# A change to a kernel

A Trainium2 kernel in raw Bass. Each change is traced through the code before it is run; then its result is given, and at the end why.

## The inputs

From the reference program:

~~~python
kernel_name = 'mk_gnn_ffn_d1_gnn_r8_a689a7'
~~~

The reference program's inputs, by name, type and shape:

~~~text
x: float32 [6250, 256]
src: int32 [100000]
dst: int32 [100000]
edge_attr_64: float32 [100000, 64]
edge_weight: float32 [100000]
L0_gnn_Wq: float32 [256, 256]
L0_gnn_bq: float32 [256]
L0_gnn_Wk: float32 [256, 256]
L0_gnn_bk: float32 [256]
L0_gnn_Wv: float32 [256, 256]
L0_gnn_bv: float32 [256]
L0_gnn_We: float32 [64, 32]
L0_gnn_be: float32 [32]
L0_gnn_Wo: float32 [256, 256]
L0_gnn_bo: float32 [256]
L0_gnn_ln1_g: float32 [256]
L0_gnn_ln1_b: float32 [256]
L0_gnn_ln2_g: float32 [256]
L0_gnn_ln2_b: float32 [256]
L0_gnn_W1: float32 [256, 1024]
L0_gnn_b1: float32 [1024]
L0_gnn_W2: float32 [1024, 256]
L0_gnn_b2: float32 [256]
L0_gnn_alpha: float32 [1]
L0_gnn_beta: float32 [1]
L0_ffn_Wg: float32 [256, 8]
L0_ffn_bg: float32 [8]
L0_ffn_W1: float32 [8, 256, 512]
L0_ffn_b1: float32 [8, 512]
L0_ffn_W2: float32 [8, 512, 256]
L0_ffn_b2: float32 [8, 256]
~~~

## The kernel

This version passes the check below. Parts that the changes do not touch are left out, as marked.

~~~python
import concourse.bass as bass
from concourse import mybir
from contextlib import ExitStack
fp32 = mybir.dt.float32
bf16 = mybir.dt.bfloat16
i32 = mybir.dt.int32
u32 = mybir.dt.uint32
ALU = mybir.AluOpType
ACT = mybir.ActivationFunctionType
AX = mybir.AxisListType
P = 128
NODES, D, HEADS, DH = 6250, 256, 8, 32
# ... lines 13 to 17 left out
WINDOWS = 50
EDGE_TILES = (EDGES + P - 1) // P
GROUP = 16
STEPS = (EDGE_TILES + WINDOWS - 1 + GROUP - 1) // GROUP * GROUP
SCOLS = (STEPS + P - 1) // P
STEPS_UP = SCOLS * P
TABLE_WINDOWS = STEPS - EDGE_TILES + 1
CHUNKS = 16
CHUNK_STEPS = STEPS // CHUNKS
# ... lines 27 to 32 stand in the diff
def bcast(ap, shape):
    return ap.broadcast_to(shape)
class Tools:
    def __init__(self, nc, ctx):
        self.nc, self.ctx = nc, ctx
    def sb(self, name, shape, dt=fp32):
        return self.ctx.enter_context(self.nc.sbuf_tensor(name, shape, dt))
    def ps(self, name, shape, dt=fp32):
        return self.ctx.enter_context(self.nc.psum_tensor(name, shape, dt))
    def sem(self, name):
        return self.ctx.enter_context(self.nc.semaphore(name))
def setup_phase(nc, g, a):
    with ExitStack() as ctx:
        t = Tools(nc, ctx)
        last_i = t.sb("last_i", [P, EDGE_TILES], i32)
# ... lines 48 to 66 left out
        loaded, consts, chain = t.sem("su_loaded"), t.sem("su_consts"), t.sem("su_chain")
        gathered, rows_out, rows_in = t.sem("su_gathered"), t.sem("su_rows_out"), t.sem("su_rows_in")
        tiles_known, laid, turned, evac = t.sem("su_tiles"), t.sem("su_laid"), t.sem("su_turned"), t.sem("su_evac")
        keys_out, x_in, stats = t.sem("su_keys_out"), t.sem("su_x_in"), t.sem("su_stats")
        block = ctx.enter_context(nc.Block())
        @block.sync
        def _(sp):
            sp.dma_start(last_i[:], bcast(a.last_dst, [P, EDGE_TILES])).then_inc(loaded, 16)
            sp.dma_start(g.xs, a.x.rearrange("(w p) d -> p w d", p=P)).then_inc(x_in, 16)
            sp.wait_ge(tiles_known, 1)
            with nc.allow_non_contiguous_dma(reason="two rows of 896 numbers"):
                sp.dma_start(a.steps_d[0:1, :].rearrange("o (c p) -> p (o c)", p=P), tile_i[:]).then_inc(rows_out, 16)
                sp.dma_start(a.steps_d[1:2, :].rearrange("o (c p) -> p (o c)", p=P), win_i[:]).then_inc(rows_out, 16)
            sp.wait_ge(rows_out, 32)
            sp.dma_start(g.tile_row[:], a.steps_d[0:1, :]).then_inc(rows_in, 16)
            sp.dma_start(g.win_row[0:1, LEAD:], a.steps_d[1:2, :]).then_inc(rows_in, 16)
            sp.wait_ge(laid, 1)
            sp.dma_start(a.keys_d[0:1, 1:1 + STEPS_UP * P].rearrange("o (c p e) -> p (o c) e", p=P, e=P),
                         key_g[:]).then_inc(keys_out, 16)
            sp.dma_start(a.keys_d[0:1, 0:1], pad[:]).then_inc(keys_out, 16)
            sp.wait_ge(keys_out, 32)
            sp.wait_ge(rows_in, 32)
        @block.gpsimd
        def _(pool):
            nc.gpsimd.iota(iota_tile[:], [[1, EDGE_TILES]], base=0, channel_multiplier=0,
                           allow_small_or_imprecise_dtypes=True).then_inc(consts, 1)
            nc.gpsimd.iota(iota_step[:], [[P, SCOLS]], base=0, channel_multiplier=1,
                           allow_small_or_imprecise_dtypes=True).then_inc(consts, 1)
            nc.gpsimd.iota(iota_p[:], [[0, 1]], base=0, channel_multiplier=1,
                           allow_small_or_imprecise_dtypes=True).then_inc(consts, 1)
            nc.gpsimd.iota(g.iota_row[:], [[1, P]], base=0, channel_multiplier=0,
                           allow_small_or_imprecise_dtypes=True).then_inc(consts, 1)
            nc.gpsimd.memset(pad[:], -5.0).then_inc(consts, 1)
            nc.gpsimd.memset(g.ones[:], 1.0).then_inc(consts, 1)
            nc.gpsimd.memset(g.win_row[0:1, 0:LEAD], 0).then_inc(consts, 1)
            pool.wait_ge(tiles_known, 1)
            for c in range(SCOLS):
                for into, rows in ((ends_g, a.ends_rows), (ew_g, a.ew_rows)):
                    nc.gpsimd.indirect_dma_start(
                        out=into[:, c, :], out_offset=None, in_=rows,
                        in_offset=bass.IndirectOffsetOnAxis(ap=tile_i[:, c:c + 1], axis=0)).then_inc(gathered, 16)
        @block.vector
        def _(dve):
# ... lines 110 to 114 left out
            dve.wait_ge(consts, 7)
# ... lines 116 to 133 left out
            dve.wait_ge(stats, WINDOWS)
# ... lines 135 to 141 left out
            for c in range(SCOLS):
                dve.wait_ge(turned, 3 * (c + 1))
# ... lines 144 to 149 left out
        def _(pe):
            pe.wait_ge(laid, 1)
            for c in range(SCOLS):
                if c >= 2:
                    pe.wait_ge(evac, c - 1)
                for n, rows in enumerate((rel_g, srcf_g, ew_g)):
                    nc.tensor.transpose(tp[c % 2][:, n * P:(n + 1) * P], rows[:, c, :], g.ident[:]).then_inc(turned, 1)
# ... lines 157 to 169 left out
def node_phase(nc, g, a):
    HALF = WINDOWS // 2
    with ExitStack() as ctx:
# ... lines 173 to 186 left out
        w_in, chain = t.sem("na_w_in"), t.sem("na_chain")
# ... lines 188 to 190 left out
        qkv_ready, q32_ready, zeroed = t.sem("na_qkv"), t.sem("na_q32"), t.sem("na_zeroed")
        hi_ready, rest_ready, mid_ready = t.sem("na_hi"), t.sem("na_rest"), t.sem("na_mid")
        kv_out = [t.sem("na_kv_out0"), t.sem("na_kv_out1")]
        block = ctx.enter_context(nc.Block())
# ... lines 195 to 197 left out
        def _(sp):
            with nc.allow_non_contiguous_dma(reason="two short vectors"):
                sp.dma_start(g1[:], a.ln1_g.rearrange("o (c p) -> p (o c)", p=P)).then_inc(w_in, 16)
                sp.dma_start(b1[:], a.ln1_b.rearrange("o (c p) -> p (o c)", p=P)).then_inc(w_in, 16)
            sp.dma_start(wqkv[:], a.wqkv.rearrange("(c p) n -> p c n", p=P)).then_inc(w_in, 16)
            sp.dma_start(bqkv[:], bcast(a.bqkv, [P, 3 * D])).then_inc(w_in, 16)
            sp.dma_start(be[:], bcast(a.be, [P, DH])).then_inc(w_in, 16)
            with sp.Fori(0, HALF) as i:
                for u in range(2):
                    w = i * 2 + u
                    sp.wait_ge(qkv_taken, w + 3)
                    sp.dma_start(k_w[bass.ds(w, 1), :, :].rearrange("o p d -> (o p) d"),
                                 kv[:, u, 0:D]).then_inc(kv_out[u], 16)
                    sp.dma_start(v_w[bass.ds(w, 1), :, :].rearrange("o p d -> (o p) d"),
                                 kv[:, u, D:2 * D]).then_inc(kv_out[u], 16)
            for u in range(2):
                sp.wait_ge(kv_out[u], 32 * HALF + 32)
        @block.gpsimd
        def _(pool):
            for part in g.q:
                nc.gpsimd.memset(part[:, WINDOWS:, :], 0.0).then_inc(zeroed, 1)
            pool.sem_inc(q_split, 2)
            with pool.Fori(0, HALF) as i:
                for u in range(2):
                    w = i * 2 + u
                    hi, mid, lo = (part[:, bass.ds(w, 1), :].rearrange("p o d -> p (o d)") for part in g.q)
                    pool.wait_ge(hi_ready, w + 1)
                    nc.gpsimd.tensor_tensor(rest[:, u, :], q32[:, u, :], hi, ALU.subtract).then_inc(rest_ready, 1)
                    pool.wait_ge(mid_ready, w + 1)
                    nc.gpsimd.tensor_tensor(lo, rest[:, u, :], mid, ALU.subtract).then_inc(q_split, 1)
            pool.wait_ge(zeroed, 3)
        @block.vector
        def _(dve):
# ... lines 231 to 243 left out
            dve.wait_ge(stats, WINDOWS)
# ... lines 245 to 311 left out
        def _(pe):
# ... lines 313 to 331 left out
            pe.sem_inc(xn_turned, 2)
            pe.sem_inc(qkv_ready, 2)
            pe.wait_ge(w_in, 80)
# ... lines 335 to 338 left out
UNIT = 4
UNITS = STEPS // UNIT
BODY = 4
TRIPS = UNITS // BODY
LEAD = UNIT
def gather_rows(nc, pool, table, rows, rows_in, staged, stage, carried):
    with pool.Fori(0, TRIPS) as i:
        for p in range(BODY):
            pool.wait_ge(staged, i * BODY + p + 1)
            pool.sem_inc(carried, 1)
            for s in range(UNIT):
                nc.gpsimd.indirect_dma_start(
                    out=rows[:, p, s, 0:D], out_offset=None, in_=table,
                    in_offset=bass.IndirectOffsetOnAxis(ap=stage[:, p, s:s + 1], axis=0)).then_inc(rows_in[p], 16)
def rows_landed(eng, rows_in, i, p):
    eng.wait_ge(rows_in[p], i * (16 * UNIT) + 16 * UNIT)
def values_of(nc, row, engine, first, count, most):
    _, values = nc.values_load_multi_w_load_instructions(
        row[0:1, bass.ds(first, count)], engines=[engine], min_val=0, max_val=most,
        skip_runtime_bounds_check_because="each row is worked out on the chip within these bounds, whatever the data is")
    return values
def score_phase(nc, g, a):
    with ExitStack() as ctx:
        t = Tools(nc, ctx)
        k = t.sb("k_rows", [P, BODY, UNIT, D])
        stage = t.sb("k_stage", [P, BODY, UNIT], i32)
# ... lines 365 to 373 left out
        k_free, ef_free, turned = t.sem("sc_k_free"), t.sem("sc_ef_free"), t.sem("sc_turned")
# ... lines 375 to 377 left out
        staged, selected, w_in = t.sem("sc_staged"), t.sem("sc_selected"), t.sem("sc_w_in")
        block = ctx.enter_context(nc.Block())
        ef_t = a.ef_t.rearrange("(t d) e -> t d e", d=ED)
        def load_edges(eng, name, n, p, first):
            eng.wait_ge(ef_free, n + 1)
# ... lines 383 to 387 left out
        def _(sp):
            sp.dma_start(we[:], a.We).then_inc(w_in, 16)
            with sp.Fori(0, TRIPS) as i:
                for p in range(BODY):
                    load_edges(sp, mybir.EngineType.SP, i * BODY + p, p, 0)
            for c in range(CHUNKS):
                sp.dma_start(g.gap[c * HEADS:(c + 1) * HEADS, :],
                             bcast(a.keys_d[0:1, c * CHUNK:c * CHUNK + CHUNK + 1], [HEADS, CHUNK + 1])).then_inc(keys_in, 16)
            sp.wait_ge(keys_in, 16 * CHUNKS)
        @block.gpsimd
        def _(pool):
            gather_rows(nc, pool, a.k_d, k, k_in, staged, stage, g.carried)
        @block.vector
        def _(dve):
# ... lines 402 to 405 left out
            dve.sem_inc(k_free, BODY)
            dve.sem_inc(ep_used, 2)
            dve.sem_inc(q_used, 2)
            def add_edges(i, n, slot):
                rows = k[:, slot % BODY, :, :].rearrange("p s (h d) -> p s h d", d=DH)
# ... lines 411 to 413 left out
                nc.vector.tensor_tensor(rows, rows, bcast(ep, [P, UNIT, HEADS, DH]), ALU.add).then_inc(ep_used, 1)
# ... lines 415 to 419 left out
            def select_ahead(n, slot):
                dve.wait_ge(turned, n + BODY)
                select(n + 3, slot + 3)
            def sum_heads(n, slot):
                dve.wait_ge(q_used, n + 3)
                nc.vector.tensor_reduce(out=g.scores[:, bass.ds(n * UNIT, UNIT), :],
                                        in_=k[:, slot % BODY, :, :].rearrange("p s (h d) -> p s h d", d=DH),
                                        op=ALU.add, axis=AX.X).then_inc(k_free, 1)
# ... lines 428 to 446 left out
        def _(act):
            def copy_turned(n, slot):
                act.wait_ge(turned, n + 1 + BODY)
# ... lines 450 to 452 left out
            def stage_rows(n, slot):
                act.wait_ge(k_free, n + 1)
                nc.scalar.copy(stage[:, slot % BODY, :], g.src[:, bass.ds(n * UNIT, UNIT)]).then_inc(staged, 1)
# ... lines 456 to 462 left out
            act.sem_inc(turn_copied, 2)
# ... lines 464 to 471 left out
        def _(pe):
            def turn(n, slot):
# ... lines 474 to 477 left out
                last.then_inc(turned, 1)
# ... lines 479 to 502 left out
            pe.sem_inc(ef_free, BODY)
            pe.sem_inc(turned, BODY)
            pe.sem_inc(onehotT_used, 2)
            pe.wait_ge(w_in, 16)
            turn(0, 0)
            project(0, 0, 0)
            with pe.Fori(0, TRIPS - 1) as i:
                trip(i, False)
            trip(TRIPS - 1, True)
def softmax_phase(nc, g, a):
    with ExitStack() as ctx:
        t = Tools(nc, ctx)
        sT = t.sb("sT", [P, CHUNK_STEPS, P])
        fwd = g.r1[:, 0:CHUNK]
        bwd = g.r1[:, CHUNK:2 * CHUNK]
        ends = t.sb("ends", [P, 4])
        row = t.sb("row", [1, 2, P])
        enter = t.sb("enter", [1, HEADS, CHUNKS])
# ... lines 521 to 527 stand in the diff
        gap_ready, chain = t.sem("mx_gap"), t.sem("mx_chain")
        weighted, turned, taken = t.sem("mx_weighted"), t.sem("mx_turned"), t.sem("mx_taken")
        ends_ready, row_ready, shift_ready, carry_ready = (t.sem("mx_ends"), t.sem("mx_row"),
                                                           t.sem("mx_shift"), t.sem("mx_carry"))
        max_ready, exp_ready, back, back_taken = t.sem("mx_max"), t.sem("mx_exp"), t.sem("mx_back"), t.sem("mx_back_t")
        block = ctx.enter_context(nc.Block())
        sT_flat = sT[:, :, :].rearrange("p j e -> p (j e)")
        gap = g.gap
        by_chunk = g.scores[:, :, :].rearrange("p (c j) h -> p c j h", j=CHUNK_STEPS)
        in_turn = g.r1[:, 0:CHUNK].rearrange("p (j c h) -> p j c h", c=CHUNKS, h=HEADS)
# ... lines 538 to 550 stand in the diff
            def link(ins):
                count[0] += 1
                ins.then_inc(chain, 1)
                dve.wait_ge(chain, count[0])
            ew = g.ew[:, 0:STEPS].rearrange("p (c j) -> p c j", j=CHUNK_STEPS)[:, :, :, None]
            for c in range(CHUNKS):
                nc.vector.tensor_tensor(in_turn[:, :, c, :], by_chunk[:, c, :, :],
                                        bcast(ew[:, c, :, :], [P, CHUNK_STEPS, HEADS]), ALU.mult).then_inc(weighted, 1)
            link(nc.vector.tensor_tensor(bwd[:], gap[:, 1:], gap[:, 0:CHUNK], ALU.not_equal))
            link(nc.vector.tensor_scalar(gap[:, 0:CHUNK], bwd[:], -BIG, None, ALU.mult))
            for b in range(BATCHES):
                dve.wait_ge(turned, b + 1)
                nc.vector.tensor_copy(sT_flat[:, b * 512:(b + 1) * 512], tps[b % 2][:]).then_inc(taken, 1)
            dve.wait_ge(taken, BATCHES)
            def sweep(turn, gaps, data, out, last, step):
                def way(ap):
                    return ap[:, ::step] if step < 0 else ap
                link(nc.vector.tensor_tensor_scan(way(out), way(gaps), way(data), -BIG, ALU.add, ALU.max))
                link(nc.vector.tensor_copy(ends[:, 0:1], out[:, last:last + 1]))
                nc.vector.tensor_reduce(out=ends[:, 1:2], in_=gaps, op=ALU.min, axis=AX.X).then_inc(ends_ready, 1)
# ... lines 571 to 601 left out
        def _(act):
            act.wait_ge(ends_ready, 1)
            act.dma_start(gap[0:P - HEADS, CHUNK:CHUNK + 1], gap[HEADS:P, 0:1]).then_inc(gap_ready, 16)
            for b in range(BATCHES):
                if b == 0:
                    act.wait_ge(max_ready, 1)
                nc.scalar.activation(sT_flat[:, b * 512:(b + 1) * 512], sT_flat[:, b * 512:(b + 1) * 512],
                                     ACT.Exp).then_inc(exp_ready, 1)
        @block.tensor
        def _(pe):
            pe.wait_ge(weighted, CHUNKS)
            for b in range(BATCHES):
# ... lines 614 to 617 left out
                last.then_inc(turned, 1)
# ... lines 619 to 632 left out
def gather_phase(nc, g, a):
    with ExitStack() as ctx:
        t = Tools(nc, ctx)
        v = t.sb("v_rows", [P, BODY, UNIT, ACC])
        stage = t.sb("v_stage", [P, BODY, UNIT], i32)
# ... lines 638 to 640 left out
        staged, selected, weighted = t.sem("ag_staged"), t.sem("ag_selected"), t.sem("ag_weighted")
        zeroed, exp_in = t.sem("ag_zeroed"), t.sem("ag_exp_in")
        PARTS = UNIT - 1
        HALF_UNIT = UNIT // 2
        summed, added, part_added = t.sem("ag_summed"), t.sem("ag_added"), t.sem("ag_part")
        block = ctx.enter_context(nc.Block())
        @block.gpsimd
        def _(pool):
            gather_rows(nc, pool, a.v_d, v, v_in, staged, stage, g.carried)
        @block.scalar
        def _(act):
            with act.Fori(0, TRIPS) as i:
                for p in range(BODY):
                    n = i * BODY + p
                    act.wait_ge(summed, n + 2)
                    nc.scalar.copy(stage[:, p, :], g.src[:, bass.ds(n * UNIT, UNIT)]).then_inc(staged, 1)
                    nc.scalar.copy(v[:, p, :, D:ACC], g.scores[:, bass.ds(n * UNIT, UNIT), :]).then_inc(exp_in, 1)
        @block.vector
        def _(dve):
# ... lines 660 to 663 left out
            def weigh(n, p, half):
                steps = slice(half * HALF_UNIT, (half + 1) * HALF_UNIT)
                rows = v[:, p, steps, 0:D].rearrange("p s (h d) -> p s h d", d=DH)
                ex = g.scores[:, bass.ds(n * UNIT + half * HALF_UNIT, HALF_UNIT), :][:, :, :, None]
                nc.vector.tensor_tensor(rows, rows, bcast(ex, [P, HALF_UNIT, HEADS, DH]), ALU.mult).then_inc(weighted, 1)
            def add(n, slot, s, win):
                into = g.acc[:, bass.ds(win, 1), :].rearrange("p o c -> p (o c)")
                if s:
                    dve.wait_ge(part_added, n * PARTS + 4 * PARTS + s)
                else:
                    dve.wait_ge(added, n + 2)
                return nc.vector.tensor_tensor(into, into, sum_ps[slot % 2][s][:, 0:ACC],
                                               ALU.add).then_inc(added if s == PARTS else part_added, 1)
            nc.vector.memset(g.acc[:], 0.0).then_inc(zeroed, 1)
            for s in range(UNIT):
                nc.vector.memset(sum_ps[1][s][:, 0:ACC], 0.0).then_inc(zeroed, 1)
            dve.sem_inc(added, 1)
            dve.sem_inc(selected, 2)
            dve.sem_inc(part_added, 3 * PARTS)
            dve.wait_ge(zeroed, 1 + UNIT)
# ... lines 684 to 703 left out
            dve.wait_ge(added, UNITS + 2)
        @block.tensor
        def _(pe):
            pe.sem_inc(summed, 1 + BODY)
            with pe.Fori(0, TRIPS) as i:
                for p in range(BODY):
                    n = i * BODY + p
                    pe.wait_ge(selected, n + 3)
                    pe.wait_ge(exp_in, n + 1)
                    pe.wait_ge(added, n + 1)
                    for s in range(UNIT):
                        if s % HALF_UNIT == 0:
                            pe.wait_ge(weighted, n * 2 + s // HALF_UNIT + 1)
                        last = nc.tensor.matmul(sum_ps[p % 2][s][:, 0:ACC], onehot[:, p % 2, s, :], v[:, p, s, :],
                                                start=True, stop=True)
                    last.then_inc(summed, 1)
def attention_out_phase(nc, g, a):
    PAIRS_W = WINDOWS // 2
    with ExitStack() as ctx:
# ... lines 723 to 732 left out
        w_in, x_in = t.sem("ao_w_in"), [t.sem("ao_x_in0"), t.sem("ao_x_in1")]
        chain, attn_ready, turned, attnT_ready = t.sem("ao_chain"), t.sem("ao_attn"), t.sem("ao_turned"), t.sem("ao_attnT")
# ... lines 735 to 737 left out
        block = ctx.enter_context(nc.Block())
# ... lines 739 to 747 left out
        def _(sp):
            def load(n, u, i, more):
                sp.wait_ge(h0_ready, n + 1)
                sp.dma_start(xs[:, u, :, :], x_w[:, bass.ds(n * 2, 2), :]).then_inc(x_in[u], 16)
            sp.dma_start(wo[:], a.Wo.rearrange("(c p) n -> p c n", p=P)).then_inc(w_in, 16)
            sp.dma_start(bo[:, 0, :], a.bo).then_inc(w_in, 16)
            sp.dma_start(alpha[:], bcast(a.alpha, [P, 1])).then_inc(w_in, 16)
            sp.sem_inc(h0_ready, 2)
            w1, w2, b1, b2, beta, gain, bias = g.ffn_weights
            sp.dma_start(w1[:], a.W1.rearrange("(c p) n -> p c n", p=P)).then_inc(ffn_in, 16)
            sp.dma_start(w2[:], a.W2.rearrange("(c p) n -> p c n", p=P)).then_inc(ffn_in, 16)
            with nc.allow_non_contiguous_dma(reason="short vectors"):
                for into, vector in ((b1, a.b1), (gain, a.ln2_g), (bias, a.ln2_b)):
                    sp.dma_start(into[:], vector.rearrange("o (c p) -> p (o c)", p=P)).then_inc(ffn_in, 16)
            sp.dma_start(b2[:], bcast(a.b2, [P, D])).then_inc(ffn_in, 16)
            sp.dma_start(beta[:], bcast(a.beta, [P, 1])).then_inc(ffn_in, 16)
            pairs(sp, load, 0)
            sp.wait_ge(ffn_in, 112)
        @block.vector
        def _(dve):
# ... lines 768 to 778 left out
            def finish(n, u, i, more):
                if more:
                    dve.wait_ge(turned, n + 1)
# ... lines 782 to 787 left out
                for s in range(2):
                    nc.vector.bn_stats(st[:, bass.ds(n * 2 + s, 1), :], g.acc[:, bass.ds(n * 2 + s, 1), 0:D]).then_inc(stats, 1)
            dve.sem_inc(x1_ready, 2)
            dve.wait_ge(w_in, 48)
# ... lines 792 to 796 left out
            dve.wait_ge(stats, WINDOWS)
# ... lines 798 to 802 left out
        def _(act):
            def take_turned(n, u):
                act.wait_ge(turned, n + 1)
                nc.scalar.copy(attnT[:, u, :, :].rearrange("p s d -> p (s d)"), tp[u][:]).then_inc(attnT_ready, 1)
# ... lines 807 to 821 left out
        def _(pe):
            def turn(n, u):
# ... lines 824 to 828 left out
                last.then_inc(turned, 1)
# ... lines 830 to 840 left out
            pe.wait_ge(w_in, 48)
# ... lines 842 to 847 left out
def ffn_phase(nc, g, a):
# ... lines 849 to 851 left out
    with ExitStack() as ctx:
# ... lines 853 to 864 left out
        chain, xn_ready, turned, xT_ready = t.sem("ff_chain"), t.sem("ff_xn"), t.sem("ff_turned"), t.sem("ff_xT")
        h_ready, h_act, y_ready = t.sem("ff_h"), t.sem("ff_h_act"), t.sem("ff_y")
        part_ready, x2_ready, y_done, stats = t.sem("ff_part"), t.sem("ff_x2"), t.sem("ff_ydone"), t.sem("ff_stats")
        var_ready, root_ready, mv_ready = t.sem("ff_var"), t.sem("ff_root"), t.sem("ff_mv")
        block = ctx.enter_context(nc.Block())
        x_w = a.x.rearrange("(w p) d -> p w d", p=P)
        @block.sync
        def _(sp):
            sp.sem_inc(y_done, 1)
            with sp.Fori(0, HALF) as i:
                sp.wait_ge(y_done, i + 1)
                sp.dma_start(xs[:], x_w[:, bass.ds(i * 2, 2), :]).then_inc(x_in, 16)
        @block.vector
        def _(dve):
# ... lines 879 to 889 left out
            def gain(n):
                dve.wait_ge(turned, n + 1)
# ... lines 892 to 895 left out
            def trip(i, last_trip):
                if not last_trip:
                    dve.wait_ge(turned, i + 1)
                    norm(i + 1)
                    gain(i + 1)
                for s in range(2):
                    dve.wait_ge(y_ready, i * 2 + s + 3)
# ... lines 903 to 910 left out
                for s in range(2):
                    nc.vector.bn_stats(st[:, bass.ds(i * 2 + s, 1), :], g.acc[:, bass.ds(i * 2 + s, 1), 0:D]).then_inc(stats, 1)
            dve.sem_inc(part_ready, 2)
# ... lines 914 to 918 left out
            dve.wait_ge(stats, WINDOWS)
# ... lines 920 to 924 left out
        def _(act):
            act.sem_inc(h_act, HR)
            with act.Fori(0, HALF) as i:
                act.wait_ge(y_ready, i * 2 + 2)
                for f in range(FC):
                    act.wait_ge(h_ready, i * FC + f + 1)
                    nc.scalar.activation(hT[:, f, :], h_ps[f % HR][:, 0:2 * P], ACT.Gelu,
                                         bias=b1[:, f:f + 1]).then_inc(h_act, 1)
            act.wait_ge(var_ready, 1)
            nc.scalar.activation(tmp[:, 2, :], tmp[:, 2, :], ACT.Sqrt).then_inc(root_ready, 1)
        @block.tensor
        def _(pe):
            def turn(n):
# ... lines 938 to 942 left out
                last.then_inc(turned, 1)
            def trip(i, last_trip):
# ... lines 945 to 954 left out
                for s in range(2):
# ... lines 956 to 960 left out
                    last.then_inc(y_ready, 1)
            pe.sem_inc(y_ready, 2)
# ... lines 963 to 966 left out
def route_phase(nc, g, a):
    W = TOKEN_WINDOWS
    SLOTS_W = 2 * W
    HALF_E = EXPERTS // 2
    RING = 4
    with ExitStack() as ctx:
        t = Tools(nc, ctx)
# ... lines 974 to 976 left out
        gs = t.sb("gs", [P, WINDOWS, EXPERTS])
        best, chosen = t.sb("best", [P, W]), t.sb("chosen", [P, W])
        work = t.sb("work", [P, W, EXPERTS])
        hot = t.sb("hot", [P, EXPERTS, W, 2])
# ... lines 981 to 983 left out
        before = t.sb("before", [P, P])
        iota_p = t.sb("iota_p_r", [P, 1])
        ends, starts, pairs, pair_ends = (t.sb(name, [P, EXPERTS]) for name in ("ends_r", "starts_r", "pairs_r", "pair_ends"))
# ... lines 987 to 998 stand in the diff
        placed, row_ready = t.sem("rt_placed"), t.sem("rt_row")
        sent = [t.sem(f"rt_sent{r}") for r in range(RING)]
        block = ctx.enter_context(nc.Block())
        @block.sync
        def _(sp):
            sp.dma_start(wg[:], a.Wg.rearrange("(c p) n -> p c n", p=P)).then_inc(w_in, 16)
            sp.dma_start(bg[:], bcast(a.bg, [P, EXPERTS])).then_inc(w_in, 16)
            sp.dma_start(g.w1[:].rearrange("p e (c n) -> p (e c) n", c=KC),
                         a.E1.rearrange("e (c p) n -> p (e c) n", p=P)).then_inc(weights_in, 16)
            sp.dma_start(g.w2[:].rearrange("p e c n -> p (e c) n"),
                         a.E2.rearrange("e (c p) n -> p (e c) n", p=P)).then_inc(weights_in, 16)
# ... lines 1010 to 1021 stand in the diff
                pool.sem_inc(g.carried, 1)
                for k in range(2):
                    nc.gpsimd.indirect_dma_start(
                        out=a.slots_d, out_offset=bass.IndirectOffsetOnAxis(ap=stage[:, r, k:k + 1], axis=0),
                        in_=rows[:, r, :], in_offset=None).then_inc(sent[r], 16)
            with pool.Fori(0, W // RING) as i:
                for r in range(RING):
                    send(i * RING + r, r)
            for w in range(W // RING * RING, W):
                send(w, w % RING)
            for r in range(RING):
                pool.wait_ge(sent[r], 32 * len(range(r, W, RING)))
        @block.scalar
        def _(act):
            def norm_pair(n, u):
                act.wait_ge(turned, n + 1)
                for s in range(2):
                    w = n * 2 + s
                    last = nc.scalar.activation(xn[:, u, s:s + 1, :], g.acc[:, bass.ds(w, 1), 0:D], ACT.Identity,
                                                bias=g.mv2[:, 1, bass.ds(w, 1)], scale=g.mv2[:, 0, bass.ds(w, 1)])
                last.then_inc(xn_ready, 1)
            act.sem_inc(turned, 2)
            with act.Fori(0, WINDOWS // 4) as i:
                for u in range(2):
                    norm_pair(i * 2 + u, u)
# ... lines 1047 to 1054 stand in the diff
            with act.Fori(0, W // RING - 1) as i:
                for r in range(RING):
                    act.wait_ge(sent[r], i * 32 + 32)
                    norm_row(i * RING + r + RING, r)
            for w in range(W // RING * RING, W):
# ... lines 1060 to 1062 left out
        def _(dve):
# ... lines 1064 to 1068 left out
            def take_xT(n, u):
                dve.wait_ge(turned, n + 3)
# ... lines 1071 to 1076 left out
            dve.sem_inc(xT_ready, 2)
            dve.sem_inc(gs_ready, 2)
            take_xT(0, 0)
            with dve.Fori(0, WINDOWS // 4) as i:
                for u in range(2):
                    take_xT(i * 2 + u + 1, 1 - u)
                    take_gates(i * 2 + u, u)
# ... lines 1084 to 1090 stand in the diff
            experts = bcast(g.iota_row[:, None, 0:EXPERTS], by_expert)
            link(nc.vector.tensor_tensor(scores, scores, bcast(bg[:, None, :], by_expert), ALU.add))
            for k in range(2):
                link(nc.vector.tensor_reduce(out=best[:], in_=scores, op=ALU.max, axis=AX.X))
                link(nc.vector.tensor_tensor(work[:], scores, bcast(best[:, :, None], by_expert), ALU.is_equal))
                link(nc.vector.scalar_tensor_tensor(work[:], work[:], -float(EXPERTS), experts, ALU.mult, ALU.add))
                link(nc.vector.tensor_reduce(out=chosen[:], in_=work[:], op=ALU.min, axis=AX.X))
                link(nc.vector.scalar_tensor_tensor(work[:], experts, -float(EXPERTS), bcast(chosen[:, :, None], by_expert),
# ... lines 1099 to 1126 left out
            nc.vector.tensor_copy(g.place[:], place[:]).then_inc(placed, 1)
# ... lines 1128 to 1134 left out
        def _(pe):
            def turn(n, u):
# ... lines 1137 to 1142 left out
                last.then_inc(turned, 1)
# ... lines 1144 to 1151 left out
            pe.sem_inc(gate_ready, 2)
            pe.wait_ge(w_in, 32)
            turn(0, 0)
            with pe.Fori(0, WINDOWS // 4) as i:
# ... lines 1156 to 1158 left out
            gates(WINDOWS // 2 - 1, 0)
# ... lines 1160 to 1165 left out
def expert_phase(nc, g, a):
    HC = EH // P
    RING = 4
# ... lines 1169 to 1175 stand in the diff
        res = t.sb("res_m", [P, 2, 2, D])
        tp = [t.ps(f"tp_m{u}", [P, 512]) for u in range(2)]
        h_ps = [t.ps(f"h_ps_m{f}", [P, 512]) for f in range(HC)]
# ... lines 1179 to 1238 stand in the diff
                expert = expert_of(mybir.EngineType.Activation, n)
                act.wait_ge(y_ready, n + 1)
                for f in range(HC):
                    act.wait_ge(h_ready, (n + 2) * HC + f + 1)
                    nc.scalar.activation(hT[:, u, f, :], h_ps[f][:, 0:2 * P], ACT.Gelu,
                                         bias=g.b1[:, bass.ds(expert, 1), f]).then_inc(h_act, 1)
            act.sem_inc(h_act, HC)
            with act.Fori(0, PAIRS // 2) as i:
                for u in range(2):
                    hidden(i * 2 + u, u)
            for n in range(PAIRS // 2 * 2, PAIRS):
                hidden(n, n % 2)
        @block.tensor
        def _(pe):
            def turn(n, r, trip):
# ... lines 1254 to 1259 left out
                last.then_inc(turned, 1)
# ... lines 1261 to 1268 left out
            def down(n, u):
                expert = expert_of(mybir.EngineType.PE, n)
                pe.wait_ge(h_act, n * HC + 2 * HC)
                pe.wait_ge(res_ready, n + 1)
                for s in range(2):
                    for f in range(HC):
                        last = nc.tensor.matmul(y_ps[u][:, s * D:(s + 1) * D], hT[:, u, f, s * P:(s + 1) * P],
                                                g.w2[:, bass.ds(expert, 1), f, :].rearrange("p o d -> p (o d)"),
                                                start=(f == 0), stop=(f == HC - 1))
                last.then_inc(y_ready, 1)
            pe.sem_inc(y_ready, 2)
            pe.sem_inc(h_ready, 2 * HC)
# ... lines 1281 to 1283 left out
            with pe.Fori(0, (PAIRS - 2) // RING) as i:
# ... lines 1285 to 1289 left out
            for n in range((PAIRS - 2) // RING * RING, PAIRS):
                if n + 1 <= LAST:
                    up(n + 1, (n + 1) % 2)
# ... lines 1293 to 1354 stand in the diff
        g = Places()
        g.carried = t.sem("carried")
        g.ident = t.sb("ident", [P, P])
        g.iota_row = t.sb("iota_row", [P, P])
        g.ones = t.sb("ones", [1, P])
        g.mv0, g.mv1, g.mv2 = (t.sb(f"mv{n}", [P, 2, WINDOWS]) for n in range(3))
        g.r1 = t.sb("r1", [P, TABLE_WINDOWS * ACC])
        g.acc = g.r1[:, :].rearrange("p (w c) -> p w c", c=ACC)
        halves = g.r1[:, :].bitcast(bf16)
        q_size = TABLE_WINDOWS * D
        with ExitStack() as edge_ctx:
            t = Tools(nc, edge_ctx)
            g.rel = t.sb("rel", [P, STEPS_UP])
            g.ew = t.sb("ew", [P, STEPS_UP])
            g.src = t.sb("src", [P, STEPS_UP], i32)
# ... lines 1370 to 1378 left out
            with ExitStack() as q_ctx:
                q_lo = Tools(nc, q_ctx).sb("q_lo", [P, TABLE_WINDOWS, D], bf16)
# ... lines 1381 to 1386 left out
        t = Tools(nc, ctx)
        with ExitStack() as ffn_ctx:
            g.ffn_weights = ffn_weights(Tools(nc, ffn_ctx))
            attention_out_phase(nc, g, a)
            ffn_phase(nc, g, a)
        g.place = t.sb("place", [P, 2 * TOKEN_WINDOWS], i32)
        g.expert_row = t.sb("expert_row", [1, PAIRS], i32)
        g.w1 = t.sb("expert_w1", [P, EXPERTS, KC * EH])
        g.w2 = t.sb("expert_w2", [P, EXPERTS, EH // P, D])
# ... lines 1396 to 1402 stand in the diff
    import numpy as np
    import concourse.bacc as bacc
    from concourse.bass_utils import run_bass_kernel_spmd
    def get(name):
        return np.ascontiguousarray(inputs[name])
    def padded(rows, n, fill=0):
        out = np.full((n,) + rows.shape[1:], fill, rows.dtype)
        out[:rows.shape[0]] = rows
        return out
    n_edges = EDGE_TILES * P
    dst = padded(get("dst"), n_edges, WINDOWS * P - 1).reshape(EDGE_TILES, P)
    ef = padded(get("edge_attr_64"), n_edges).reshape(EDGE_TILES, P, ED)
    row = lambda name: get("L0_" + name).reshape(1, -1)
    arrays = {
        "x": padded(get("x"), WINDOWS * P),
        "ends_rows": np.concatenate([dst, padded(get("src"), n_edges).reshape(EDGE_TILES, P)], axis=1),
# ... lines 1419 to 1421 left out
        "wqkv": np.concatenate([get("L0_gnn_W" + c) for c in "qkv"], axis=1),
        "bqkv": np.concatenate([row("gnn_b" + c) for c in "qkv"], axis=1),
# ... lines 1424 to 1428 left out
        "E2": get("L0_ffn_W2"), "eb2": row("ffn_b2"),
    }
    nc = bacc.Bacc("TRN2", target_bir_lowering=False, num_devices=1)
# ... lines 1432 to 1442 stand in the diff
    result = run_bass_kernel_spmd(nc, [{"in_" + name: array for name, array in arrays.items()}], core_ids=[0])
    return np.ascontiguousarray(result.results[0]["out"][:NODES])
~~~

## The check

Each version is built for the chip and then run in the instruction-level simulator with its race detector on. The run must end, and the outputs must be finite and agree with the reference within bounds. A version can fail by a data race, a semaphore race, a deadlock, NaN or inf, wrong values, a read of memory that it has not written, or a refusal by the build. The simulator fills memory that was never written with NaN and refuses most reads of bytes that still belong to an earlier tile. The race detector takes semaphore waits and drains, with what follows from them, as order. Queue order serves between TensorE's matmuls and transposes, except in the row-tile case below; on another engine it does not order a compute instruction's write after an earlier compute instruction's read, whatever the distance. It also counts as data races, when nothing orders them, two engines on one PSUM bank and 32-partition quadrant, reads included; two matmuls from different row tiles of one tiling mode into one bank and quadrant; and two Pool instructions in which different Q7 cores both read or both write the same 16 partitions, the cores being counted from each operand's start partition. A wait on an engine's compute instruction covers its earlier compute instructions. Most reads of SBUF or PSUM bytes last written under another tensor's name are refused, padding included.

## Change 1, to the kernel above

~~~diff
--- before.py
+++ after.py
@@ -27,6 +27,7 @@
 CHUNK = CHUNK_STEPS * P
 ACC = D + HEADS
 TOKEN_WINDOWS = (NODES + P - 1) // P
+OUT_WINDOWS = TOKEN_WINDOWS + 2
 PAIRS = (2 * TOKEN_WINDOWS * P + EXPERTS * (2 * P - 1)) // (2 * P)
 BIG = 1e30
 TINY = 1e-30
@@ -521,7 +522,7 @@
         swept = t.sb("swept", [1, HEADS, CHUNKS])
         shifted = t.sb("shifted", [1, P])
         carry = t.sb("carry", [P, 2])
-        zeros = t.sb("zeros", [P, D])
+        zeros = t.sb("zeros", [P, 2, D + 1])
         tps = [t.ps(f"mx_ps{u}", [P, 512]) for u in range(2)]
         row_ps = t.ps("row_ps", [P, 512])
         zeroed, slots_cleared = t.sem("mx_zeroed"), t.sem("mx_cleared")
@@ -538,13 +539,17 @@
         BATCHES = CHUNK_STEPS // 4
         @block.gpsimd
         def _(pool):
-            nc.gpsimd.memset(zeros[:], 0.0).then_inc(zeroed, 1)
+            nc.gpsimd.memset(zeros[:, :, 0:D], 0.0).then_inc(zeroed, 1)
+            for s in range(2):
+                nc.gpsimd.iota(zeros[:, s, D:D + 1].bitcast(i32), [[0, 1]], base=(TOKEN_WINDOWS + s) * P,
+                               channel_multiplier=1).then_inc(zeroed, 1)
         @block.sync
         def _(sp):
-            sp.wait_ge(zeroed, 1)
-            sp.dma_start(a.slots_d.rearrange("(b p) d -> p b d", p=P),
-                         bcast(zeros[:, None, :], [P, 2 * PAIRS, D])).then_inc(slots_cleared, 16)
-            sp.wait_ge(slots_cleared, 16)
+            sp.wait_ge(zeroed, 3)
+            for s in range(2):
+                sp.dma_start(a.slots_d.rearrange("(n s p) d -> p n s d", s=2, p=P)[:, :, s, :],
+                             bcast(zeros[:, s:s + 1, :], [P, PAIRS, D + 1])).then_inc(slots_cleared, 16)
+            sp.wait_ge(slots_cleared, 32)
         @block.vector
         def _(dve):
             count = [0]
@@ -987,12 +992,13 @@
         pairs_i = t.sb("pairs_i", [P, EXPERTS], i32)
         of_pair = t.sb("of_pair", [1, PAIRS])
         place = t.sb("place_f", [P, SLOTS_W])
-        rows = t.sb("rows_r", [P, RING, D])
+        rows = t.sb("rows_r", [P, RING, D + 1])
+        tokens = t.sb("tokens", [P, W], i32)
         stage = t.sb("stage_r", [P, RING, 2], i32)
         tp = [t.ps(f"tp_r{u}", [P, 512]) for u in range(2)]
         gate_ps = [t.ps(f"gate_ps{u}", [P, 512]) for u in range(2)]
         count_ps = [t.ps(f"count_ps{n}", [P, 512]) for n in range(4)]
-        w_in, weights_in = t.sem("rt_w_in"), t.sem("rt_weights_in")
+        w_in, weights_in, y_out = t.sem("rt_w_in"), t.sem("rt_weights_in"), t.sem("rt_y_out")
         xn_ready, turned, xT_ready = t.sem("rt_xn"), t.sem("rt_turned"), t.sem("rt_xT")
         gate_ready, gs_ready = t.sem("rt_gate"), t.sem("rt_gs")
         consts, chain, hot_ready, counted = t.sem("rt_consts"), t.sem("rt_chain"), t.sem("rt_hot"), t.sem("rt_counted")
@@ -1010,12 +1016,15 @@
             with nc.allow_non_contiguous_dma(reason="short vectors"):
                 sp.dma_start(g.b1[:], a.eb1.rearrange("e (c p) -> p e c", p=P)).then_inc(weights_in, 16)
             sp.dma_start(g.b2[:].rearrange("p e d -> p (e d)"), bcast(a.eb2, [P, EXPERTS * D])).then_inc(weights_in, 16)
+            sp.dma_start(a.out.rearrange("(w p) d -> p w d", p=P), g.acc[:, 0:OUT_WINDOWS, 0:D]).then_inc(y_out, 16)
             sp.wait_ge(weights_in, 64)
+            sp.wait_ge(y_out, 16)
         @block.gpsimd
         def _(pool):
             nc.gpsimd.iota(iota_p[:], [[0, 1]], base=0, channel_multiplier=1,
                            allow_small_or_imprecise_dtypes=True).then_inc(consts, 1)
             nc.gpsimd.memset(ones[:], 1.0).then_inc(consts, 1)
+            nc.gpsimd.iota(tokens[:], [[P, W]], base=0, channel_multiplier=1).then_inc(consts, 1)
             pool.wait_ge(placed, 1)
             def send(w, r):
                 pool.wait_ge(row_ready, w + 1)
@@ -1047,8 +1056,9 @@
             norm_pair(WINDOWS // 2 - 1, 0)
             act.wait_ge(placed, 1)
             def norm_row(w, r):
-                nc.scalar.activation(rows[:, r:r + 1, :], g.acc[:, bass.ds(w, 1), 0:D], ACT.Identity,
+                nc.scalar.activation(rows[:, r:r + 1, 0:D], g.acc[:, bass.ds(w, 1), 0:D], ACT.Identity,
                                      bias=g.mv2[:, 1, bass.ds(w, 1)], scale=g.mv2[:, 0, bass.ds(w, 1)])
+                nc.scalar.copy(rows[:, r, D:D + 1].bitcast(i32), tokens[:, bass.ds(w, 1)])
                 nc.scalar.copy(stage[:, r, :], g.place[:, bass.ds(w * 2, 2)]).then_inc(row_ready, 1)
             for r in range(RING):
                 norm_row(r, r)
@@ -1084,7 +1094,7 @@
             take_gates(WINDOWS // 2 - 1, 0)
             dve.wait_ge(gs_ready, WINDOWS // 2 + 2)
             dve.wait_ge(w_in, 32)
-            dve.wait_ge(consts, 2)
+            dve.wait_ge(consts, 3)
             link(nc.vector.tensor_scalar(before[:], g.iota_row[:], iota_p[:], None, ALU.is_gt))
             scores = gs[:, 0:W, :]
             by_expert = [P, W, EXPERTS]
@@ -1169,7 +1179,7 @@
     LAST = PAIRS - 1
     with ExitStack() as ctx:
         t = Tools(nc, ctx)
-        x = t.sb("x_m", [P, RING, 2, D])
+        x = t.sb("x_m", [P, RING, 2, D + 1])
         xT = t.sb("xT_m", [P, 2, KC, 2 * P])
         w1 = t.sb("w1_now", [P, 2, KC * EH])
         hT = t.sb("hT_m", [P, 2, HC, 2 * P])
@@ -1179,60 +1189,65 @@
         y_ps = [t.ps(f"y_ps_m{u}", [P, 512]) for u in range(2)]
         x_in = [t.sem(f"mo_x_in{r}") for r in range(RING)]
         turned, fed, h_ready, h_act = t.sem("mo_turned"), t.sem("mo_fed"), t.sem("mo_h"), t.sem("mo_hact")
-        y_ready, res_ready, out_done = t.sem("mo_y"), t.sem("mo_res"), [t.sem("mo_out0"), t.sem("mo_out1")]
+        y_ready, res_ready, added, left = t.sem("mo_y"), t.sem("mo_res"), t.sem("mo_added"), t.sem("mo_left")
         block = ctx.enter_context(nc.Block())
         slots = a.slots_d.rearrange("(n s p) d -> p n s d", s=2, p=P)
-        results = a.results_d.rearrange("(n s p) d -> p n s d", s=2, p=P)
         def expert_of(name, n):
             return values_of(nc, g.expert_row, name, n, 1, EXPERTS - 1)[0]
         @block.sync
         def _(sp):
             def load(n, r):
-                sp.wait_ge(turned, n + 1)
+                sp.wait_ge(left, n + 1)
                 sp.dma_start(x[:, r:r + 1, :, :], slots[:, bass.ds(n, 1), :, :]).then_inc(x_in[r], 16)
-            def store(n, u):
-                sp.wait_ge(res_ready, n + 3)
-                sp.dma_start(results[:, bass.ds(n, 1), :, :], res[:, u:u + 1, :, :]).then_inc(out_done[u], 16)
-            sp.sem_inc(turned, RING)
+            sp.sem_inc(left, RING)
             for n in range(RING):
                 load(n, n)
             with sp.Fori(0, (PAIRS - RING) // RING) as i:
                 for r in range(RING):
-                    store(i * RING + r, r % 2)
                     load(i * RING + r + RING, r)
-            for n in range((PAIRS - RING) // RING * RING, PAIRS):
-                store(n, n % 2)
-                if n + RING < PAIRS:
-                    load(n + RING, n % RING)
-            for u in range(2):
-                sp.wait_ge(out_done[u], 16 + 16 * len(range(u, PAIRS, 2)))
+            for n in range(PAIRS // RING * RING, PAIRS):
+                load(n, n % RING)
+        @block.gpsimd
+        def _(pool):
+            def add(n, r):
+                pool.wait_ge(res_ready, n + 3)
+                pool.sem_inc(g.carried, 1)
+                for s in range(2):
+                    nc.gpsimd.indirect_dma_start(
+                        out=a.out, out_offset=bass.IndirectOffsetOnAxis(ap=x[:, r, s, D:D + 1].bitcast(i32), axis=0),
+                        in_=res[:, r % 2, s, :], in_offset=None, compute_op=ALU.add).then_inc(added, 16)
+                pool.wait_ge(added, n * 32 + 32)
+                pool.sem_inc(left, 1)
+            with pool.Fori(0, PAIRS // RING) as i:
+                for r in range(RING):
+                    add(i * RING + r, r)
+            for n in range(PAIRS // RING * RING, PAIRS):
+                add(n, n % RING)
         @block.vector
         def _(dve):
             def feed(n, u, expert):
-                dve.wait_ge(turned, n + 1 + RING)
+                dve.wait_ge(turned, n + 1)
                 dve.wait_ge(h_ready, n * HC + 1)
                 nc.vector.tensor_copy(xT[:, u, :, :].rearrange("p c n -> p (c n)"), tp[u][:])
                 nc.vector.tensor_copy(w1[:, u:u + 1, :], g.w1[:, bass.ds(expert, 1), :]).then_inc(fed, 1)
-            def take(n, i, u, expert):
+            def take(n, u, expert):
                 dve.wait_ge(y_ready, n + 3)
-                dve.wait_ge(out_done[u], i * 16 + 16)
+                dve.wait_ge(left, n + RING - 1)
                 nc.vector.tensor_tensor(res[:, u, :, :], y_ps[u][:].rearrange("p (s d) -> p s d", s=2),
                                         bcast(g.b2[:, bass.ds(expert, 1), :], [P, 2, D]), ALU.add).then_inc(res_ready, 1)
             dve.sem_inc(fed, 2)
             dve.sem_inc(res_ready, 2)
-            for u in range(2):
-                dve.sem_inc(out_done[u], 16)
             for n in range(2):
                 feed(n, n, expert_of(mybir.EngineType.DVE, n))
             with dve.Fori(0, (PAIRS - 2) // 2) as i:
                 for u in range(2):
                     n = i * 2 + u
                     feed(n + 2, u, expert_of(mybir.EngineType.DVE, n + 2))
-                    take(n, i, u, expert_of(mybir.EngineType.DVE, n))
+                    take(n, u, expert_of(mybir.EngineType.DVE, n))
             for n in range((PAIRS - 2) // 2 * 2, PAIRS):
                 if n + 2 <= LAST:
                     feed(n + 2, n % 2, expert_of(mybir.EngineType.DVE, n + 2))
-                take(n, n // 2, n % 2, expert_of(mybir.EngineType.DVE, n))
+                take(n, n % 2, expert_of(mybir.EngineType.DVE, n))
         @block.scalar
         def _(act):
             def hidden(n, u):
@@ -1293,62 +1308,6 @@
                 if n + 2 <= LAST:
                     turn(n + 2, (n + 2) % RING, (n + 2) // RING)
                 down(n, n % 2)
-def combine_phase(nc, g, a):
-    W = TOKEN_WINDOWS
-    RING = 4
-    with ExitStack() as ctx:
-        t = Tools(nc, ctx)
-        rows = t.sb("rows_c", [P, RING, 2, D])
-        stage = t.sb("stage_c", [P, RING, 2], i32)
-        both = t.sb("both", [P, RING, D])
-        out = t.sb("out_c", [P, RING, D])
-        rows_in, out_done = [t.sem(f"cb_in{r}") for r in range(RING)], [t.sem(f"cb_out{r}") for r in range(RING)]
-        staged, added, out_ready = t.sem("cb_staged"), t.sem("cb_added"), t.sem("cb_ready")
-        block = ctx.enter_context(nc.Block())
-        out_w = a.out.rearrange("(w p) d -> p w d", p=P)
-        def windows(eng, step):
-            with eng.Fori(0, W // RING) as i:
-                for r in range(RING):
-                    step(i * RING + r, r, i)
-            for w in range(W // RING * RING, W):
-                step(w, w % RING, w // RING)
-        @block.gpsimd
-        def _(pool):
-            def fetch(w, r, i):
-                pool.wait_ge(staged, w + 1)
-                pool.sem_inc(g.carried, 1)
-                for k in range(2):
-                    nc.gpsimd.indirect_dma_start(
-                        out=rows[:, r, k, :], out_offset=None, in_=a.results_d,
-                        in_offset=bass.IndirectOffsetOnAxis(ap=stage[:, r, k:k + 1], axis=0)).then_inc(rows_in[r], 16)
-            windows(pool, fetch)
-        @block.scalar
-        def _(act):
-            def stage_places(w, r, i):
-                act.wait_ge(added, w + 1)
-                nc.scalar.copy(stage[:, r, :], g.place[:, bass.ds(w * 2, 2)]).then_inc(staged, 1)
-            windows(act, stage_places)
-        @block.vector
-        def _(dve):
-            def add(w, r, i):
-                dve.wait_ge(rows_in[r], i * 32 + 32)
-                nc.vector.tensor_tensor(both[:, r, :], rows[:, r, 0, :], rows[:, r, 1, :], ALU.add).then_inc(added, 1)
-                dve.wait_ge(added, w + 1 + RING)
-                dve.wait_ge(out_done[r], i * 16 + 16)
-                nc.vector.tensor_tensor(out[:, r:r + 1, :], both[:, r:r + 1, :], g.acc[:, bass.ds(w, 1), 0:D],
-                                        ALU.add).then_inc(out_ready, 1)
-            dve.sem_inc(added, RING)
-            for r in range(RING):
-                dve.sem_inc(out_done[r], 16)
-            windows(dve, add)
-        @block.sync
-        def _(sp):
-            def store(w, r, i):
-                sp.wait_ge(out_ready, w + 1)
-                sp.dma_start(out_w[:, bass.ds(w, 1), :], out[:, r:r + 1, :]).then_inc(out_done[r], 16)
-            windows(sp, store)
-            for r in range(RING):
-                sp.wait_ge(out_done[r], 16 + 16 * len(range(r, W, RING)))
 def program(nc, a):
     with ExitStack() as ctx:
         t = Tools(nc, ctx)
@@ -1396,7 +1355,6 @@
         g.b1, g.b2 = t.sb("expert_b1", [P, EXPERTS, EH // P]), t.sb("expert_b2", [P, EXPERTS, D])
         route_phase(nc, g, a)
         expert_phase(nc, g, a)
-        combine_phase(nc, g, a)
 class Places:
     pass
 def kernel(**inputs):
@@ -1432,11 +1390,10 @@
     a = Places()
     for name, array in arrays.items():
         a.__dict__[name] = nc.dram_tensor("in_" + name, array.shape, mybir.dt.from_np(array.dtype), kind="ExternalInput").ap()
-    a.out = nc.dram_tensor("out", (TOKEN_WINDOWS * P, D), fp32, kind="ExternalOutput").ap()
+    a.out = nc.dram_tensor("out", (OUT_WINDOWS * P, D), fp32, kind="ExternalOutput").ap()
     a.k_d = nc.dram_tensor("k_table", (WINDOWS * P, D), fp32, kind="Internal").ap()
     a.v_d = nc.dram_tensor("v_table", (WINDOWS * P, D), fp32, kind="Internal").ap()
-    a.slots_d = nc.dram_tensor("slots_table", (PAIRS * 2 * P, D), fp32, kind="Internal").ap()
-    a.results_d = nc.dram_tensor("results_table", (PAIRS * 2 * P, D), fp32, kind="Internal").ap()
+    a.slots_d = nc.dram_tensor("slots_table", (PAIRS * 2 * P, D + 1), fp32, kind="Internal").ap()
     a.steps_d = nc.dram_tensor("steps_scratch", (2, STEPS_UP), i32, kind="Internal").ap()
     a.keys_d = nc.dram_tensor("keys_scratch", (1, 1 + STEPS_UP * P), fp32, kind="Internal").ap()
     program(nc, a)
~~~

### Trace

1. Hunks in order.
- `OUT_WINDOWS = TOKEN_WINDOWS + 2`: 49 + 2 = 51 windows, 6528 rows.
- Softmax: `zeros` becomes [P, 2, D + 1]. Two iotas fill column D through an i32 view, `zeroed` goes to 3, and two clears of `slots_d` bring `slots_cleared` to 32.
- Route: `rows_r` is D + 1 wide; `tokens` and `y_out` are new; SP stores `g.acc` to `out`; `consts` goes to 3; ACT writes the token number into column D.
- Expert: `x_m` is D + 1 wide. `out_done`, the store and SP's `turned` increments go. `left` and `added` arrive, with a Pool loop of accumulating scatters into `a.out`.
- `combine_phase` and `results_d` go; `out` and `slots_d` change shape.

2. Softmax fill. The memset writes columns 0 to 255 of both halves, and the iotas write column 256 with (49 + s) * 128 + p: 6272..6399 for s = 0 and 6400..6527 for s = 1. Is any byte of `zeros` unwritten when SP reads 257 columns? No. The three Pool instructions each increment `zeroed`, and `sp.wait_ge(zeroed, 3)` needs all of them. All three outputs start at partition 0, so every core keeps its own partitions. The bytes are moved fp32 to fp32 without a cast, so the integers arrive as bits; as floats they are finite subnormals.

3. Clear shapes. The destination `[:, :, s, :]` is [P, PAIRS, 257] and the broadcast source has the same shape. The two DMAs differ in s, so their rows are disjoint. Two increments of 16 meet the wait of 32. Growth is 514 - 256 floats, 1032 bytes per partition, in a phase whose full total is not printed.

4. Route store: `g.acc[:, 0:OUT_WINDOWS, 0:D]` needs 51 windows. Does `g.acc` have them? It has TABLE_WINDOWS = STEPS - EDGE_TILES + 1, at least 50, and EDGES is left out. The printed `part[:, WINDOWS:, :]` memset on tables of TABLE_WINDOWS windows would be empty at exactly 50, so at least 51 is indicated.
Is window 50 written? `nc.vector.memset(g.acc[:], 0.0)` covers every window, under the same tensor `r1`, and after `gather_phase` the later loops touch 0 to 49. The destination view is [P, 51, 256], matching.

5. Does anything write `g.acc` while SP reads it? The printed route lines only read it (`norm_pair`, `norm_row`). The FFN phase writes it in an earlier block. `sp.wait_ge(y_out, 16)` stands before the block's end, so the store has landed before the expert block accumulates.

6. `tokens` is w * 128 + p, at most 6271. Who orders ACT's read after Pool's iota? DVE waits `consts` 3, later increments `placed`, and ACT waits `placed` 1. ACT has no direct wait, but the chain reaches it. An ACT copy goes through fp32 per the Trainium skill on ScalarE; 6271 is far below 2^24, so i32 to i32 is exact. The copies of `stage` already have that form.
`row_ready` is on the last of three ACT instructions and covers the earlier two. Ring reuse: `norm_row(4, 0)` waits `sent[0]` >= 32, which is both scatters from slot 0, so column D is safe too. The other `consts` waiters, if any, are on left-out lines; the first two increments keep their place.

7. Scatter width: `rows[:, r, :]` is 257 and the `slots_d` row is 257. Every row thus holds either a real token number or its filled dummy.

8. Loads. `left` starts at 4 from SP. load(3) waits 4. load(4) waits 5, which is add(0)'s increment. load(n) waits n + 1, reached by add(n - 4). SP's loop covers 4 up to PAIRS // 4 * 4 - 1, and the tail loop the rest: every n once, with r = n % 4. add(n - 4) followed take(n - 4), which followed PE's down(n - 4), which is later on PE than turn(n - 4). So PE has read the slot, and the index column was consumed before `added` filled.

9. `res`. take(n) waits `left` >= n + 3. take(0): 3, met by SP's 4. take(2): 5, after add(0). take(n) therefore follows add(n - 2), the last user of `res[:, n % 2]`. add uses `r % 2`, equal to n % 2 since RING is 4. `res_ready` starts at 2, and add(n) waits n + 3, which is take(n)'s increment. Can Pool's `left` increment arrive before SP's? add(0) follows take(0), which saw SP's, so the increments are ordered.

10. `added`: two DMAs of 16 per n, wait n * 32 + 32, and no later DMA is issued before it passes. That is the full count, so no mixed fill arises. `pool.sem_inc(left, 1)` comes after that sequencer wait; it signals a DMA whose completion has been waited for, not an engine instruction still in flight.

11. `turned`: SP's 4 increments went, and `feed` dropped RING from its wait, so feed(0) waits 1, turn(0)'s increment. Only PE is printed as incrementing it. Line 1254 onward is left out, so `turn`'s slices of `x` are unseen; it now needs columns below D, and slicing in P-wide blocks would give that.

12. Deadlock? PE issues up(n+1), turn(n+2), down(n). turn(n+2) needs load(n+2), hence add(n-2), hence take(n-2), hence down(n-2), which is earlier on PE, and feed(n) on DVE, which needs turn(n), also earlier. take(n-2) needs add(n-4). Every dependency points backward. At the tail nothing waits on `left` beyond take's PAIRS + 2, and add(PAIRS - 3) delivers that.

13. Accumulation collisions. The Trainium skill on DMA warns that a repeated destination in one accumulating DMA, or two accumulates in flight on the same bytes, lose an addend. Can a pair of 256 slots name a token twice? PAIRS allows each expert's count to round up to 256, so a pair belongs to one expert, and the second choice excludes the first through the `chosen` mask; a token occurs once per expert. Dummies are p-distinct inside one DMA, and s separates the two DMAs in flight. Across pairs, the wait on `added` orders them. The hazard is closed. A detector treating a scatter as covering the whole table would already have met two unordered ones in `send`.

14. Legality: accumulate goes from Pool, the required software path. The index is [P, 1] i32 by a same-size bitcast, 4-byte aligned. Its order after the load runs x_in, turn, down, y_ready, take, res_ready, add. Largest index 6527 is below 6528.

15. Values: `out` = acc, then y + b2 for each of two experts; the removed phase computed both + acc. Only fp32 summation order changes. Dummy results land in rows 6272 and up, and `[:NODES]` drops them.

16. Weighing: no printed line gives a fault. The riskiest new access is the pair of unordered accumulates into `a.out`, closed by per-s dummy rows and `pool.wait_ge(added, n * 32 + 32)`. Remaining doubt sits with the unseen EDGES value, the unseen `turn`, and space in the softmax phase. The forecast is a pass.

Verdict before the run: it passes the check (chance of passing: 83 in 100).

### Result

The version passed the check.

## Why change 1 passed

A near version failed with a data race:

~~~text
RaceCondition: Single-core race (core 0)
READ(out) without proper synchronization with prior op WRITE(out) that updates mo_added to 176, but this READ only waited on mo_added >= 160. Both are SDMA packets (numbered per (queue, engine) ring, over the whole run, in the order their producers registered them): prior is packet #1786 on SWDGE queue 0 (qPoolDynamic) engine 8; current is packet #1787 on SWDGE queue 0 (qPoolDynamic) engine 8: same ring (engine 8), but no packet from #1786 up to (not including) #1787 carries DMB, and a bit on the later packet itself orders nothing before it. Remedy: DMB on the earlier packet (or one between th [cut]
[cut]
~~~

From that version to this one:

~~~diff
--- before.py
+++ after.py
@@ -28,4 +28,5 @@
 ACC = D + HEADS
 TOKEN_WINDOWS = (NODES + P - 1) // P
+OUT_WINDOWS = TOKEN_WINDOWS + 2
 PAIRS = (2 * TOKEN_WINDOWS * P + EXPERTS * (2 * P - 1)) // (2 * P)
 BIG = 1e30
@@ -522,5 +523,5 @@
         shifted = t.sb("shifted", [1, P])
         carry = t.sb("carry", [P, 2])
-        zeros = t.sb("zeros", [P, D + 1])
+        zeros = t.sb("zeros", [P, 2, D + 1])
         tps = [t.ps(f"mx_ps{u}", [P, 512]) for u in range(2)]
         row_ps = t.ps("row_ps", [P, 512])
@@ -539,13 +540,15 @@
         @block.gpsimd
         def _(pool):
-            nc.gpsimd.memset(zeros[:, 0:D], 0.0).then_inc(zeroed, 1)
-            nc.gpsimd.iota(zeros[:, D:D + 1].bitcast(i32), [[0, 1]], base=TOKEN_WINDOWS * P,
-                           channel_multiplier=1).then_inc(zeroed, 1)
+            nc.gpsimd.memset(zeros[:, :, 0:D], 0.0).then_inc(zeroed, 1)
+            for s in range(2):
+                nc.gpsimd.iota(zeros[:, s, D:D + 1].bitcast(i32), [[0, 1]], base=(TOKEN_WINDOWS + s) * P,
+                               channel_multiplier=1).then_inc(zeroed, 1)
         @block.sync
         def _(sp):
-            sp.wait_ge(zeroed, 2)
-            sp.dma_start(a.slots_d.rearrange("(b p) d -> p b d", p=P),
-                         bcast(zeros[:, None, :], [P, 2 * PAIRS, D + 1])).then_inc(slots_cleared, 16)
-            sp.wait_ge(slots_cleared, 16)
+            sp.wait_ge(zeroed, 3)
+            for s in range(2):
+                sp.dma_start(a.slots_d.rearrange("(n s p) d -> p n s d", s=2, p=P)[:, :, s, :],
+                             bcast(zeros[:, s:s + 1, :], [P, PAIRS, D + 1])).then_inc(slots_cleared, 16)
+            sp.wait_ge(slots_cleared, 32)
         @block.vector
         def _(dve):
@@ -1014,5 +1017,5 @@
                 sp.dma_start(g.b1[:], a.eb1.rearrange("e (c p) -> p e c", p=P)).then_inc(weights_in, 16)
             sp.dma_start(g.b2[:].rearrange("p e d -> p (e d)"), bcast(a.eb2, [P, EXPERTS * D])).then_inc(weights_in, 16)
-            sp.dma_start(a.out.rearrange("(w p) d -> p w d", p=P), g.acc[:, 0:WINDOWS, 0:D]).then_inc(y_out, 16)
+            sp.dma_start(a.out.rearrange("(w p) d -> p w d", p=P), g.acc[:, 0:OUT_WINDOWS, 0:D]).then_inc(y_out, 16)
             sp.wait_ge(weights_in, 64)
             sp.wait_ge(y_out, 16)
@@ -1388,5 +1391,5 @@
     for name, array in arrays.items():
         a.__dict__[name] = nc.dram_tensor("in_" + name, array.shape, mybir.dt.from_np(array.dtype), kind="ExternalInput").ap()
-    a.out = nc.dram_tensor("out", (WINDOWS * P, D), fp32, kind="ExternalOutput").ap()
+    a.out = nc.dram_tensor("out", (OUT_WINDOWS * P, D), fp32, kind="ExternalOutput").ap()
     a.k_d = nc.dram_tensor("k_table", (WINDOWS * P, D), fp32, kind="Internal").ap()
     a.v_d = nc.dram_tensor("v_table", (WINDOWS * P, D), fp32, kind="Internal").ap()
~~~

The most fragile place is the pair of accumulating scatters in `add`. Both are issued before `pool.wait_ge(added, n * 32 + 32)`, so nothing orders the reads and writes of s = 1 after the writes of s = 0 of one pair. They must therefore never name the same row of `a.out`.

Real tokens keep them apart if each token appears once per expert. Empty slots are kept apart by `base=(TOKEN_WINDOWS + s) * P`: half 0 points at rows 6272..6399 and half 1 at 6400..6527.

The near version filled both halves from one `zeros` with `base=TOKEN_WINDOWS * P`, so partition p of either half named row 6272 + p. Its message fits: 160 is the count after n = 4, and 176 is the first scatter of n = 5. The READ is then likely the s = 1 scatter of that pair, meeting an empty slot of s = 0 in the same row.

The rule is the DMA skill page's: an accumulate reads its destination and writes later, and one ring does not order a later DMA's read or write after an earlier DMA's write. The message agrees. `OUT_WINDOWS` gives the second dummy window its rows, and the route store fills them.

On a chip, an addend lost there would fall in rows that `[:NODES]` drops (not run).

The trace in hindsight. The forecast was right. Step 13 decided it: it asked whether two accumulates in flight share a row, and closed that by the s-dependent dummy rows and the wait on `added`. The near version's message confirms that the hazard is real when those rows coincide.

Recounted: 1032 bytes of growth, 6271 as the last token, 6527 as the last row, take(2) waiting 5, and PAIRS + 2 as the last wait on `left`.

Step 4 inferred at least 51 table windows with EDGES left out, and its "the later loops touch 0 to 49" rests on left-out lines. Step 11 rested on the unseen `turn`, and step 13's exclusion of the first choice on a line cut short. For the checked inputs the pass settles these doubts and the softmax space, but it does not show which windows the loops touch; the full memset of `g.acc` makes that immaterial to the store.

To carry over. When a change replaces a gather-and-add by accumulating scatters, list every destination row of the DMAs in flight together, padding slots included, and check that no two name the same row unless a full completion wait stands between them.
